# A change to a kernel

A Trainium2 kernel in raw Bass. Each change is traced through the code before it is run; then its result is given, and at the end why.

## The inputs

From the reference program:

~~~python
kernel_name = 'mk_vit_tower_cls_d1_tok_img1024_r4_7347ae'
~~~

The reference program's inputs, by name, type and shape:

~~~text
x: float32 [16, 3, 112, 112]
cls_tok: float32 [1, 1, 256]
L0_tok_W: float32 [256, 768]
L0_attn_Wq: float32 [256, 256]
L0_attn_bq: float32 [256]
L0_attn_Wk: float32 [256, 256]
L0_attn_bk: float32 [256]
L0_attn_Wv: float32 [256, 256]
L0_attn_bv: float32 [256]
L0_attn_Wo: float32 [256, 256]
L0_attn_bo: float32 [256]
L0_ffn_gate_w: float32 [16, 256]
L0_ffn_w_gate: float32 [16, 256, 128]
L0_ffn_w_up: float32 [16, 256, 128]
L0_ffn_w_down: float32 [16, 128, 256]
L0_ffn_ws_gate: float32 [256, 128]
L0_ffn_ws_up: float32 [256, 128]
L0_ffn_ws_down: float32 [128, 256]
~~~

## The kernel

This version passes the check below. Parts that the changes do not touch are left out, as marked.

~~~python
from contextlib import ExitStack
import concourse.bass as bass
from concourse import mybir
F32 = mybir.dt.float32
BF16 = mybir.dt.bfloat16
ALU = mybir.AluOpType
ACT = mybir.ActivationFunctionType
AX = mybir.AxisListType
P = 128
BATCH = 16
SEQ = 50
DIM = 256
KD = DIM // P
HEADS = 16
HD = DIM // HEADS
TILES = BATCH // 2
TT = 2 * SEQ
SECOND = 64
ROWS = SECOND + SEQ
TOKENS = BATCH * SEQ
PATCH_IN = 768
KP = PATCH_IN // P
EXPERTS = 16
NEXP = EXPERTS + 1
FF = 128
WEXP = KD * 2 * FF + DIM
PAIRS = HEADS // 2
GROUPS = P // (2 * HD)
VCOL = 2 * HD + 2
# ... lines 30 to 40 stand in the diff
        def sem(name):
            return ctx.enter_context(nc.semaphore(name))
        bank = [ctx.enter_context(nc.psum_tensor(f"bank{i}", [P, 512], F32)) for i in range(4)]
        score_ps = ctx.enter_context(nc.psum_tensor("score_ps", [P, GROUPS, 512], F32))
        xp = sb("xp", [P, TILES, KP * TT])
        wp = sb("wp", [P, KP, DIM])
        cls = sb("cls", [TT, DIM])
        wq = sb("wq", [P, KD, DIM])
        wk = sb("wk", [P, KD, DIM])
        wv = sb("wv", [P, KD, DIM])
        wo = sb("wo", [P, KD, DIM])
        bias = sb("bias", [P, 6])
        bo = sb("bo", [TT, DIM])
        wexp = sb("wexp", [P, NEXP * WEXP])
        wroute = sb("wroute", [P, KD, EXPERTS])
        rope = sb("rope", [P, 2, SEQ])
        ident = sb("ident", [P, P])
# ... lines 58 to 62 left out
        vmask = sb("vmask", [TT, DIM])
        iota = sb("iota", [TT, EXPERTS])
        power = sb("power", [TT, 1])
        h = sb("h", [TT, TILES, DIM])
        hb = sb("hb", [TT, TILES, DIM])
        stats = sb("stats", [TT, 6])
        mv = sb("mv", [TT, 2 * TILES, 2])
        ve = sb("ve", [TT, 2 * TILES])
        rstd = sb("rstd", [TT, 2 * TILES])
        hln = sb("hln", [TT, 2, DIM])
        hlnT = sb("hlnT", [P, KD, TILES, TT])
        hlnD = sb("hlnD", [P, KD, BATCH, 2, SEQ])
        qb = sb("qb", [P, 2, HALF])
        qc = sb("qc", [P, 2, HALF])
        qs = sb("qs", [P, 2, HALF])
        qr = sb("qr", [P, 2, HALF])
        kf = sb("kf", [P, 2, HALF])
        qT = sb("qT", [P, KD, TILES, TT])
        kM = sb("kM", [P, KD, 2, TILES, TT])
        vbd = sb("vbd", [TT, BATCH, PAIRS, VCOL])
        spare = xp[0:ROWS, :, :].rearrange("p t d -> p (t d)")
        shifted = spare[:, 0:2 * HEADS * SEQ].rearrange("p (n s) -> p n s", n=2)
        probs = spare[:, 2 * HEADS * SEQ:4 * HEADS * SEQ].rearrange("p (n s) -> p n s", n=2)
        probsT = sb("probsT", [TT, 2, PAIRS, ROWS])
        mx = sb("mx", [ROWS, HEADS])
# ... lines 88 to 103 stand in the diff
        cls_in = sem("cls_in")
        ident_in = sem("ident_in")
        wqk_in = sem("wqk_in")
        wvo_in = sem("wvo_in")
        ones_in = sem("ones_in")
        wexp_in = sem("wexp_in")
        tok_done = sem("tok_done")
        h_ready = sem("h_ready")
        hb_ready = sem("hb_ready")
        dve_step = sem("dve_step")
        ve_ready = sem("ve_ready")
        rstd_ready = sem("rstd_ready")
        hln_ready = sem("hln_ready")
        lnT_done = sem("lnT_done")
        hlnT_ready = sem("hlnT_ready")
        hlnD_ready = sem("hlnD_ready")
        proj_done = sem("proj_done")
        qb_ready = sem("qb_ready")
        qc_ready = sem("qc_ready")
        rope_done = sem("rope_done")
        kM_ready = sem("kM_ready")
        v_done = sem("v_done")
        v_ready = sem("v_ready")
        mask_ready = sem("mask_ready")
        s_done = sem("s_done")
        shift_done = sem("shift_done")
        exp_done = sem("exp_done")
        pt_done = sem("pt_done")
        ptev_act = sem("ptev_act")
        ptev_dve = sem("ptev_dve")
        o_done = sem("o_done")
        o_ready = sem("o_ready")
        ot_done = sem("ot_done")
        attnT_ready = sem("attnT_ready")
        wo_done = sem("wo_done")
# ... lines 139 to 154 stand in the diff
        @block.sync
        def _(sp):
            sp.dma_start(wp[:, :, :], w_patch).then_inc(wp_in, 16)
            for t in range(TILES):
                sp.dma_start(xp[:, t, :], x_patches[:, t, :]).then_inc(x_in[t], 16)
                if t == 0:
                    sp.dma_start(cls[:, :], cls_rows).then_inc(cls_in, 16)
                    sp.dma_start(power[:, :], c_power).then_inc(cls_in, 16)
                    sp.dma_start(ident[:, :], c_ident).then_inc(ident_in, 16)
            sp.dma_start(wq[:, :, :], w_q).then_inc(wqk_in, 16)
            sp.dma_start(wk[:, :, :], w_k).then_inc(wqk_in, 16)
            sp.dma_start(bias[:, :], biases).then_inc(small_in, 16)
            sp.dma_start(bo[:, :], bo_row.partition_broadcast(TT)).then_inc(small_in, 16)
            sp.dma_start(wroute[:, :, :], w_route).then_inc(small_in, 16)
            sp.dma_start(rope[:, :, :], c_rope).then_inc(small_in, 16)
            sp.dma_start(mask_f[:, :], c_mask).then_inc(small_in, 16)
            sp.dma_start(spread_f[:, :], c_spread).then_inc(small_in, 16)
            sp.dma_start(kmask[:, :], c_kmask).then_inc(small_in, 16)
            sp.dma_start(vmask[:, :], c_vmask).then_inc(small_in, 16)
            sp.dma_start(iota[:, :], c_iota).then_inc(small_in, 16)
            sp.dma_start(wv[:, :, :], w_v).then_inc(wvo_in, 16)
# ... lines 176 to 188 stand in the diff
                nc.gpsimd.tensor_tensor(rstd[:, n:n + 1], ve[:, n:n + 1], power[:, :], ALU.pow).then_inc(rstd_ready, 1)
            pool.wait_ge(small_in, 16 * 9)
            pool.wait_ge(h_ready, TILES)
            for t in range(TILES):
                nc.gpsimd.tensor_tensor(hb[:, t, :], h[:, t, :], bo[:, :], ALU.add).then_inc(hb_ready, 1)
            for j in range(8):
                pool.wait_ge(qb_ready, j + 1)
                cos = rope[:, 0:1, :].to_broadcast([P, HALF // SEQ, SEQ])
                nc.gpsimd.tensor_tensor(qc[:, j % 2, :].rearrange("p (b s) -> p b s", s=SEQ),
                                        qb[:, j % 2, :].rearrange("p (b s) -> p b s", s=SEQ),
                                        cos, ALU.mult).then_inc(qc_ready, 1)
# ... lines 200 to 205 stand in the diff
                act.wait_ge(lnT_done, t + 1)
                for c in range(KD):
                    src = lnT_ps[t % 2][:, c * TT:(c + 1) * TT].rearrange("p (b o s) -> p b o s", b=2, o=1)
                    nc.scalar.copy(hlnD[:, c, 2 * t:2 * t + 2, :, :],
                                   src.to_broadcast([P, 2, 2, SEQ])).then_inc(hlnD_ready, 1)
            act.wait_ge(small_in, 16 * 9)
            def mask_keys(j):
                half, c = j // 4, (j % 4) // 2
                act.wait_ge(rope_done, j + 1)
                for i in range(2):
                    dst = kM[:, c, i, half * HALF_TILES:(half + 1) * HALF_TILES, :].rearrange("p t s -> p (t s)")
                    nc.scalar.activation(dst, kf[:, (j // 2) % 2, :], ACT.Copy,
                                         scale=kmask[:, i:i + 1]).then_inc(kM_ready, 1)
            for j in range(8):
                act.wait_ge(proj_done, j + 1)
                if j >= 2:
                    act.wait_ge(rope_done, j - 1)
                nc.scalar.activation(qb[:, j % 2, :], bank[j % 2][:, 0:HALF], ACT.Identity,
# ... lines 224 to 233 left out
            for t in range(TILES):
                if t + 1 < TILES:
                    exponentials(t + 1)
                act.wait_ge(pt_done, 2 * t + 1)
                if t >= 2:
                    act.wait_ge(o_done, t - 1)
                nc.scalar.copy(probsT[:, t % 2, 0:GROUPS, :],
                               bank[0][0:TT, 0:GROUPS * ROWS].rearrange("p (n q) -> p n q", n=GROUPS)).then_inc(ptev_act, 1)
                act.wait_ge(ot_done, t + 1)
                for c in range(KD):
                    src = bank[3][:, c * ROWS:c * ROWS + ROWS]
                    for b in range(2):
                        nc.scalar.activation(attnT[:, c, t, b * SEQ:(b + 1) * SEQ],
                                             src[:, b * SECOND:b * SECOND + SEQ], ACT.Identity,
                                             bias=bias[:, 4 + c:5 + c]).then_inc(attnT_ready, 1)
            for t in range(TILES):
                act.wait_ge(lnT_done, TILES + t + 1)
                nc.scalar.copy(hlnT[:, :, t, :],
                               lnT_ps[t % 2][:, 0:KD * TT].rearrange("p (c s) -> p c s", c=KD)).then_inc(hlnT_ready, 1)
# ... lines 253 to 271 stand in the diff
            def in_order(instruction):
                steps[0] += 1
                instruction.then_inc(dve_step, 1)
                dve.wait_ge(dve_step, steps[0])
            def statistics(n, rows):
                in_order(nc.vector.bn_stats(stats[:, :], rows))
                in_order(nc.vector.bn_aggr(mv[:, n, :], stats[:, :]))
# ... lines 279 to 287 stand in the diff
                if t < TILES:
                    dve.wait_ge(tok_done, t + 1)
                    nc.vector.tensor_tensor(h[:, t, :], bank[t % 2][0:TT, 0:DIM], cls[:, :], ALU.add).then_inc(h_ready, 1)
                    dve.wait_ge(h_ready, t + 1)
                    statistics(t, h[:, t, :])
                if t >= 1:
                    normalise(t - 1, t - 1)
            dve.wait_ge(small_in, 16 * 9)
            nc.vector.tensor_copy(mask[:, :], mask_f[:, :]).then_inc(mask_ready, 1)
            nc.vector.tensor_copy(spread[:, :], spread_f[:, :]).then_inc(mask_ready, 1)
            for j in range(8):
                half, c, keys = j // 4, (j % 4) // 2, j % 2
                dve.wait_ge(qb_ready, j + 1)
                in_order(nc.vector.stream_shuffle(qs[:, j % 2, :], qb[:, j % 2, :], SWAP))
                sine = rope[:, 1:2, :].to_broadcast([P, HALF // SEQ, SEQ])
                in_order(nc.vector.tensor_tensor(qr[:, j % 2, :].rearrange("p (b s) -> p b s", s=SEQ),
                                                 qs[:, j % 2, :].rearrange("p (b s) -> p b s", s=SEQ),
                                                 sine, ALU.mult))
# ... lines 306 to 310 left out
                else:
                    dst = qT[:, c, half * HALF_TILES:(half + 1) * HALF_TILES, :].rearrange("p t s -> p (t s)")
                nc.vector.tensor_tensor(dst, qc[:, j % 2, :], qr[:, j % 2, :], ALU.add).then_inc(rope_done, 1)
            for b in range(BATCH):
                dve.wait_ge(v_done, b + 1)
                nc.vector.tensor_tensor(vbd[:, b, :, 0:2 * HD],
                                        bank[2 + b % 2][0:TT, 0:DIM].rearrange("p (n d) -> p n d", n=PAIRS),
                                        vmask[:, :].rearrange("p (n d) -> p n d", n=PAIRS), ALU.mult).then_inc(v_ready, 1)
            def shift(t):
                dve.wait_ge(s_done, t + 1)
                in_order(nc.vector.tensor_reduce(mx[:, :].rearrange("p (g s) -> p g s", g=GROUPS), tile_scores(),
                                                 AX.X, ALU.max))
                if t >= 2:
                    dve.wait_ge(exp_done, t - 1)
                nc.vector.tensor_tensor(
                    shifted[:, t % 2, :].rearrange("p (g s k) -> p g s k", g=GROUPS, k=SEQ), tile_scores(),
                    mx[:, :].rearrange("p (g s o) -> p g s o", g=GROUPS, o=1).to_broadcast([ROWS, GROUPS, 4, SEQ]),
                    ALU.subtract).then_inc(shift_done, 1)
            shift(0)
            for t in range(TILES):
# ... lines 331 to 335 left out
                nc.vector.tensor_copy(probsT[:, t % 2, GROUPS:PAIRS, :],
                                      bank[1][0:TT, 0:GROUPS * ROWS].rearrange("p (n q) -> p n q", n=GROUPS)).then_inc(ptev_dve, 1)
                dve.wait_ge(o_done, t + 1)
                outs = bank[2][0:ROWS, 0:PAIRS * VCOL].rearrange("p (n v) -> p n v", v=VCOL)
                in_order(nc.vector.reciprocal(rinv[:, :].rearrange("p (n i) -> p n i", i=2), outs[:, :, 2 * HD:VCOL]))
                if t >= 2:
                    dve.wait_ge(ot_done, t - 1)
                nc.vector.tensor_tensor(
                    attn[:, t % 2, :].rearrange("p (n i d) -> p n i d", i=2, d=HD),
                    outs[:, :, 0:2 * HD].rearrange("p n (i d) -> p n i d", i=2),
                    rinv[:, :].rearrange("p (n i o) -> p n i o", i=2, o=1).to_broadcast([ROWS, PAIRS, 2, HD]),
                    ALU.mult).then_inc(o_ready, 1)
            dve.wait_ge(hb_ready, TILES)
            for t in range(TILES + 1):
                if t < TILES:
                    dve.wait_ge(wo_done, t + 1)
                    nc.vector.tensor_tensor(h[:, t, :], bank[t % 2][0:TT, 0:DIM], hb[:, t, :], ALU.add).then_inc(h2_ready, 1)
                    dve.wait_ge(h2_ready, t + 1)
                    statistics(TILES + t, h[:, t, :])
                if t >= 1:
                    normalise(TILES + t - 1, t - 1)
            dve.wait_ge(gexp_ready, 1)
            in_order(nc.vector.tensor_scalar_add(ge[:, :, :], ge[:, :, :], 1.0))
            in_order(nc.vector.reciprocal(gs[:, :, :], ge[:, :, :]))
            wide = [TT, TILES, EXPERTS]
            def column(i):
                return top[:, i, :].rearrange("p (t o) -> p t o", o=1).to_broadcast(wide)
            iotas = iota[:, :].rearrange("p (o e) -> p o e", o=1).to_broadcast(wide)
            def choose(i, onehot):
                in_order(nc.vector.tensor_reduce(top[:, i, :], gs[:, :, :], AX.X, ALU.max))
                in_order(nc.vector.tensor_tensor(rtmp[:, :, :], gs[:, :, :], column(i), ALU.is_equal))
                in_order(nc.vector.tensor_tensor(rtmp[:, :, :], rtmp[:, :, :], iotas, ALU.mult))
                in_order(nc.vector.tensor_reduce(top[:, i + 2, :], rtmp[:, :, :], AX.X, ALU.min))
                in_order(nc.vector.tensor_tensor(onehot[:, :, :], iotas, column(i + 2), ALU.is_equal))
# ... lines 370 to 400 stand in the diff
                t = n % TILES
                pe.wait_ge(hln_ready, n + 1)
                if n >= TILES + 2:
# ... lines 404 to 411 stand in the diff
            pe.wait_ge(ident_in, 16)
            for t in range(TILES + 2):
                if t < TILES:
                    pe.wait_ge(x_in[t], 16)
                    if t >= 2:
                        pe.wait_ge(h_ready, t - 1)
                    for k in range(KP):
                        last = nc.tensor.matmul(bank[t % 2][0:TT, 0:DIM], xp[:, t, k * TT:(k + 1) * TT], wp[:, k, :],
                                                start=(k == 0), stop=(k == KP - 1))
                    last.then_inc(tok_done, 1)
                if t >= 2:
                    transposes(t - 2)
            pe.wait_ge(wqk_in, 32)
            pe.wait_ge(h_ready, TILES)
            pe.wait_ge(hlnD_ready, KD * TILES)
            for j in range(8):
                half, c, w = j // 4, (j % 4) // 2, (wq, wk)[j % 2]
                if j >= 2:
                    pe.wait_ge(qb_ready, j - 1)
                for k in range(KD):
                    last = nc.tensor.matmul(bank[j % 2][:, 0:HALF], w[:, k, c * P:(c + 1) * P],
                                            hlnD[:, k, 2 * half * HALF_TILES:2 * (half + 1) * HALF_TILES, 0, :],
                                            start=(k == 0), stop=(k == KD - 1))
                last.then_inc(proj_done, 1)
            pe.wait_ge(wvo_in, 32)
            for b in range(BATCH):
                if b >= 2:
                    pe.wait_ge(v_ready, b - 1)
                for k in range(KD):
                    last = nc.tensor.matmul(bank[2 + b % 2][0:TT, 0:DIM], hlnD[:, k, b, :, :], wv[:, k, :],
                                            start=(k == 0), stop=(k == KD - 1))
                last.then_inc(v_done, 1)
# ... lines 444 to 446 left out
            def scores(t):
                if t >= 1:
                    pe.wait_ge(shift_done, t)
                for g in range(GROUPS):
                    nc.tensor.matmul(score_ps[0:ROWS, g, 0:4 * SEQ], spread[:, :], mask[:, :],
                                     start=True, stop=False, skip_group_check=True)
                for c in range(KD):
                    for b in range(2):
                        for g in range(GROUPS):
                            rows = slice(2 * HD * g, 2 * HD * (g + 1))
                            last = nc.tensor.matmul(
                                score_ps[b * SECOND:b * SECOND + SEQ, g, c * 2 * SEQ:(c + 1) * 2 * SEQ],
                                qT[rows, c, t, b * SEQ:(b + 1) * SEQ], kM[rows, c, :, t, b * SEQ:(b + 1) * SEQ],
                                start=False, stop=True, skip_group_check=True)
                last.then_inc(s_done, 1)
# ... lines 462 to 464 left out
            for t in range(TILES):
# ... lines 466 to 468 left out
                for c in range(KD):
                    if t >= 1:
                        pe.wait_ge((ptev_act, ptev_dve)[c], t)
                    for g in range(GROUPS):
                        col = (g * KD + c) * 2 * SEQ
                        last = nc.tensor.transpose(bank[c][0:TT, g * ROWS:(g + 1) * ROWS],
                                                   probs[:, t % 2, col:col + 2 * SEQ], ident[0:ROWS, 0:ROWS])
                    last.then_inc(pt_done, 1)
# ... lines 477 to 480 left out
                for b in range(2):
                    width = SECOND if b == 0 else SEQ
                    for n in range(PAIRS):
                        last = nc.tensor.matmul(bank[2][b * SECOND:b * SECOND + width, n * VCOL:(n + 1) * VCOL],
                                                probsT[:, t % 2, n, b * SECOND:b * SECOND + width],
                                                vbd[:, 2 * t + b, n, :], start=True, stop=True)
                last.then_inc(o_done, 1)
# ... lines 488 to 490 left out
                for c in range(KD):
                    last = nc.tensor.transpose(bank[3][:, c * ROWS:(c + 1) * ROWS], attn[:, t % 2, c * P:(c + 1) * P],
                                               ident[0:ROWS, 0:ROWS])
                last.then_inc(ot_done, 1)
            def gate(t):
                pe.wait_ge(hlnT_ready, t + 1)
                for k in range(KD):
                    last = nc.tensor.matmul(score_ps[0:TT, 0, t * EXPERTS:(t + 1) * EXPERTS], hlnT[:, k, t, :],
                                            wroute[:, k, :], start=(k == 0), stop=(k == KD - 1))
                last.then_inc(gate_done, 1)
            pe.wait_ge(attnT_ready, 4 * TILES)
            for t in range(TILES + 3):
                if t < TILES:
                    if t >= 2:
                        pe.wait_ge(h2_ready, t - 1)
                    for k in range(KD):
                        last = nc.tensor.matmul(bank[t % 2][0:TT, 0:DIM], attnT[:, k, t, :], wo[:, k, :],
                                                start=(k == 0), stop=(k == KD - 1))
                    last.then_inc(wo_done, 1)
                if 2 <= t < TILES + 2:
                    transposes(TILES + t - 2)
# ... lines 512 to 545 stand in the diff
        return np.asarray(inputs[name])
    x = f("x")
    side = x.shape[2] // 16
    patches = x.reshape(BATCH, 3, side, 16, side, 16).transpose(0, 2, 4, 1, 3, 5).reshape(BATCH, SEQ - 1, PATCH_IN)
    rows = np.zeros((BATCH, SEQ, PATCH_IN), np.float32)
    rows[:, 1:] = patches
    x_patches = rows.reshape(TILES, TT, KP, P).transpose(3, 0, 2, 1).reshape(P, TILES, KP * TT)
    w_patch = f("L0_tok_W").T.reshape(KP, P, DIM).transpose(1, 0, 2)
    cls_rows = np.zeros((TT, DIM), np.float32)
    cls_rows[[0, SEQ]] = f("cls_tok").reshape(DIM)
    def projection(name):
        return f(name).T.reshape(KD, P, DIM).transpose(1, 0, 2)
    bq, bk, bv = (f(f"L0_attn_b{n}").reshape(KD, P) for n in "qkv")
    biases = np.stack([bq[0], bk[0], bq[1], bk[1], bv[0], bv[1]], axis=1)
    gate = np.concatenate([f("L0_ffn_w_gate"), f("L0_ffn_ws_gate")[None]]).reshape(NEXP, KD, P, FF)
    up = np.concatenate([f("L0_ffn_w_up"), f("L0_ffn_ws_up")[None]]).reshape(NEXP, KD, P, FF)
    down = np.concatenate([f("L0_ffn_w_down"), f("L0_ffn_ws_down")[None]])
    both = np.concatenate([gate, up], axis=3).transpose(2, 0, 1, 3).reshape(P, NEXP, KD * 2 * FF)
    w_experts = np.concatenate([both, down.transpose(1, 0, 2)], axis=2).reshape(P, NEXP * WEXP)
    w_route = f("L0_ffn_gate_w").T.reshape(KD, P, EXPERTS).transpose(1, 0, 2)
    inv = (np.float32(1.0) / np.power(np.float32(10000.0), np.arange(0, HD, 2, dtype=np.float32) / np.float32(HD))).astype(np.float32)
    angle = np.outer(np.arange(SEQ, dtype=np.float32), inv).astype(np.float32)
    angle = np.concatenate([angle, angle], axis=1)
    sign = np.where(np.arange(HD) < HD // 2, -1.0, 1.0).astype(np.float32)
    c_rope = np.stack([np.tile(np.cos(angle).T, (P // HD, 1)), np.tile((np.sin(angle) * sign).T, (P // HD, 1))], axis=1)
    later = np.arange(SEQ)[None, :] > np.arange(SEQ)[:, None]
    c_mask = np.tile(np.where(later, -1e30, 0.0), (1, 4))
    c_spread = np.zeros((SEQ, ROWS))
    c_spread[np.arange(SEQ), np.arange(SEQ)] = 1.0
    c_spread[np.arange(SEQ), SECOND + np.arange(SEQ)] = 1.0
    of_head = (np.arange(P) // HD) % 2
    c_kmask = np.stack([of_head == 0, of_head == 1], axis=1) * HD ** -0.5
    second_half = np.arange(TT) >= SEQ
    c_vmask = (second_half[:, None] == ((np.arange(DIM) // HD) % 2 == 1)[None, :]) * 1.0
# ... lines 580 to 592 stand in the diff
    import concourse.bacc as bacc
    from concourse.bass_utils import run_bass_kernel_spmd
# ... lines 595 to 600 stand in the diff
    return result.results[0]["out"].reshape(BATCH, SEQ, DIM)
~~~

## The check

Each version is built for the chip and then run in the instruction-level simulator with its race detector on. The run must end, and the outputs must be finite and agree with the reference within bounds. A version can fail by a data race, a semaphore race, a deadlock, NaN or inf, wrong values, a read of memory that it has not written, or a refusal by the build. The simulator fills memory that was never written with NaN and refuses most reads of bytes that still belong to an earlier tile.

## Change 1, to the kernel above

~~~diff
--- before.py
+++ after.py
@@ -30,11 +30,15 @@
 HALF_TILES = TILES // 2
 HALF = HALF_TILES * TT
 EPS = 1e-5
-LN_COUNT = DIM
+SLOTS = 2 * TOKENS
+BLOCKS = (SLOTS - EXPERTS) // P + EXPERTS
+UNROLL = 4
+STORE = 5
+FULL = TOKENS // P + 1
 SWAP = [(i // HD) * HD + (i + HD // 2) % HD for i in range(32)]
 def vit_block(nc, x_patches, w_patch, cls_rows, w_q, w_k, w_v, w_o, biases, bo_row,
               w_experts, w_route, c_rope, c_ident, c_mask, c_spread, c_kmask, c_vmask, c_ones,
-              c_iota, c_power, out):
+              c_iota, c_power, c_before, c_limits, sorted_x, sorted_y, out):
     with ExitStack() as ctx:
         def sb(name, shape, dt=F32):
             return ctx.enter_context(nc.sbuf_tensor(name, shape, dt))
@@ -88,16 +92,38 @@
         rinv = sb("rinv", [ROWS, HEADS])
         attn = sb("attn", [ROWS, 2, DIM])
         attnT = sb("attnT", [P, KD, TILES, TT])
-        sg = sb("sg", [TT, 2, FF])
-        act_rows = sb("act_rows", [TT, 2, FF])
-        actT = sb("actT", [P, 2, TT])
+        keys_space = kM[:, :, :, :, :].rearrange("p c i t s -> p (c i t s)")
+        hrows = keys_space[0:TT, 0:TILES * DIM].rearrange("p (t d) -> p t d", t=TILES)
+        xr = keys_space[:, TILES * DIM:TILES * DIM + UNROLL * DIM].rearrange("p (t d) -> p t d", t=UNROLL)
+        query_space = qT[:, :, :, :].rearrange("p c t s -> p (c t s)")
+        yr = query_space[:, 0:UNROLL * DIM].rearrange("p (t d) -> p t d", t=UNROLL)
+        xT = query_space[:, UNROLL * DIM:(UNROLL + 2) * DIM].rearrange("p (n d) -> p n d", n=2)
+        gathered = vbd[:, :, :, :].rearrange("p b n v -> p (b n v)")[:, 0:2 * TILES * DIM].rearrange(
+            "p (t i d) -> p t i d", t=TILES, i=2)
+        values_space = hlnD[:, :, :, :, :].rearrange("p c b i s -> p (c b i s)")
+        sg_shared = values_space[:, 0:TOKENS].rearrange("p (n s) -> p n s", n=2)
+        act_shared = values_space[:, TOKENS:2 * TOKENS].rearrange("p (n s) -> p n s", n=2)
+        sg = sb("sg", [P, 2, FF])
+        act_rows = sb("act_rows", [P, 2, FF])
+        actT = sb("actT", [P, 2, P])
+        zero = sb("zero", [P, DIM])
+        before = sb("before", [TT, TT])
+        ones = sb("ones", [TT, P])
+        limits = sb("limits", [P, FULL + BLOCKS])
+        chosen = sb("chosen", [TT, TILES, EXPERTS])
+        begun = sb("begun", [P, EXPERTS, FULL])
+        blocks = sb("blocks", [P, 3, EXPERTS])
+        until = sb("until", [1, BLOCKS, EXPERTS])
+        owner = sb("owner", [1, BLOCKS])
+        owner_i = sb("owner_i", [1, BLOCKS], mybir.dt.int32)
+        slot = sb("slot", [TT, 2, TILES])
+        slot_i = sb("slot_i", [TT, 2, TILES], mybir.dt.int32)
         ge = sb("ge", [TT, TILES, EXPERTS])
         gs = sb("gs", [TT, TILES, EXPERTS])
         one1 = sb("one1", [TT, TILES, EXPERTS])
         one2 = sb("one2", [TT, TILES, EXPERTS])
         rtmp = sb("rtmp", [TT, TILES, EXPERTS])
         top = sb("top", [TT, 8, TILES])
-        route = sb("route", [TT, TILES, NEXP])
         x_in = [sem(f"x_in{t}") for t in range(TILES)]
         wp_in = sem("wp_in")
         small_in = sem("small_in")
@@ -139,16 +165,47 @@
         h2_ready = sem("h2_ready")
         gate_done = sem("gate_done")
         gexp_ready = sem("gexp_ready")
-        route_ready = sem("route_ready")
+        table_in = sem("table_in")
+        zero_ready = sem("zero_ready")
+        sorted_zeroed = sem("sorted_zeroed")
+        chosen_ready = sem("chosen_ready")
+        ranks_done = sem("ranks_done")
+        slots_ready = sem("slots_ready")
+        owner_ready = sem("owner_ready")
+        scattered = sem("scattered")
+        gu_shared = sem("gu_shared")
+        silu_shared = sem("silu_shared")
+        act_shared_ready = sem("act_shared_ready")
+        y_shared = sem("y_shared")
+        shared_added = sem("shared_added")
+        xr_in = [sem(f"xr_in{n}") for n in range(UNROLL)]
+        xT_done = sem("xT_done")
+        xT_ready = sem("xT_ready")
         gu_done = sem("gu_done")
         silu_ready = sem("silu_ready")
         act_ready = sem("act_ready")
         actT_done = sem("actT_done")
         actT_ready = sem("actT_ready")
         y_done = sem("y_done")
+        y_ready = sem("y_ready")
+        y_out = [sem(f"y_out{n}") for n in range(UNROLL)]
+        gathered_in = [sem(f"gathered_in{t}") for t in range(TILES)]
         acc_ready = sem("acc_ready")
         out_done = sem("out_done")
         block = ctx.enter_context(nc.Block())
+        ranks_ps = score_ps[:, 1, 0:(TILES + 1) * EXPERTS].rearrange("p (t e) -> p t e", e=EXPERTS)
+        def in_blocks(engine, step):
+            for m in range(2 * UNROLL):
+                step(m // UNROLL, m, m % UNROLL, m)
+            with engine.Fori(2, BLOCKS // UNROLL) as i:
+                for n in range(UNROLL):
+                    step(i, i * UNROLL + n, n, None)
+            for m in range(BLOCKS, BLOCKS + STORE + 1):
+                step(m // UNROLL, m, m % UNROLL, m)
+        def runs(known, stage):
+            return known is None or stage <= known < BLOCKS + stage
+        def later_than(known, stage, back):
+            return known is None or known - stage >= back
         lnT_ps = [bank[2], bank[3]]
         def tile_scores():
             return score_ps[0:ROWS, :, 0:4 * SEQ].rearrange("p g (s k) -> p g s k", k=SEQ)
@@ -176,13 +233,32 @@
             sp.dma_start(wo[:, :, :], w_o).then_inc(wvo_in, 16)
             sp.dma_start(vbd[:, :, :, 2 * HD:VCOL],
                          c_ones.rearrange("p (b n j) -> p b n j", b=BATCH, n=PAIRS)).then_inc(ones_in, 16)
+            sp.dma_start(before[:, :], c_before).then_inc(table_in, 16)
+            sp.dma_start(limits[:, :], c_limits.partition_broadcast(P)).then_inc(table_in, 16)
+            sp.wait_ge(zero_ready, 1)
+            sp.dma_start(sorted_x.rearrange("(n p) d -> p n d", p=P),
+                         zero[:, :].rearrange("p (o d) -> p o d", o=1).to_broadcast([P, BLOCKS, DIM])).then_inc(sorted_zeroed, 16)
             sp.dma_start(wexp[:, :], w_experts).then_inc(wexp_in, 16)
-            for t in range(TILES):
-                sp.wait_ge(acc_ready, (NEXP - 1) * TILES + t + 1)
+            sp.wait_ge(scattered, 16 * 2 * TILES)
+            def step(i, m, n, known):
+                if runs(known, 0):
+                    if later_than(known, 0, UNROLL):
+                        sp.wait_ge(xT_done, m - UNROLL + 1)
+                    sp.dma_start(xr[:, n, :], sorted_x[bass.ds(m * P, P), :]).then_inc(xr_in[n], 16)
+                if runs(known, STORE):
+                    u = m - STORE
+                    sp.wait_ge(y_ready, u + 1)
+                    s = (n - STORE) % UNROLL
+                    sp.dma_start(sorted_y[bass.ds(u * P, P), :], yr[:, s, :]).then_inc(y_out[s], 16)
+            in_blocks(sp, step)
+            for t in range(TILES):
+                sp.wait_ge(acc_ready, 2 * (t + 1))
                 sp.dma_start(out[t * TT:(t + 1) * TT, :], h[:, t, :]).then_inc(out_done, 16)
             sp.wait_ge(out_done, 16 * TILES)
         @block.gpsimd
         def _(pool):
+            nc.gpsimd.memset(zero[:, :], 0.0).then_inc(zero_ready, 1)
+            nc.gpsimd.memset(ones[:, :], 1.0).then_inc(zero_ready, 1)
             pool.wait_ge(cls_in, 32)
             for n in range(TILES):
                 pool.wait_ge(ve_ready, n + 1)
@@ -200,6 +276,21 @@
             for n in range(TILES, 2 * TILES):
                 pool.wait_ge(ve_ready, n + 1)
                 nc.gpsimd.tensor_tensor(rstd[:, n:n + 1], ve[:, n:n + 1], power[:, :], ALU.pow).then_inc(rstd_ready, 1)
+            pool.wait_ge(sorted_zeroed, 16)
+            pool.wait_ge(slots_ready, 1)
+            pool.wait_ge(hln_ready, 2 * TILES)
+            for t in range(TILES):
+                for i in range(2):
+                    nc.gpsimd.indirect_dma_start(
+                        out=sorted_x, out_offset=bass.IndirectOffsetOnAxis(slot_i[:, i, t:t + 1], 0),
+                        in_=hrows[:, t, :], in_offset=None).then_inc(scattered, 16)
+            for n in range(UNROLL):
+                pool.wait_ge(y_out[n], 16 * (BLOCKS // UNROLL))
+            for t in range(TILES):
+                for i in range(2):
+                    nc.gpsimd.indirect_dma_start(
+                        out=gathered[:, t, i, :], out_offset=None, in_=sorted_y,
+                        in_offset=bass.IndirectOffsetOnAxis(slot_i[:, i, t:t + 1], 0)).then_inc(gathered_in[t], 16)
         @block.scalar
         def _(act):
             for t in range(TILES):
@@ -253,19 +344,24 @@
             act.wait_ge(gate_done, TILES)
             nc.scalar.activation(ge[:, :, :].rearrange("p t e -> p (t e)"), score_ps[0:TT, 0, 0:TILES * EXPERTS],
                                  ACT.Exp, scale=-1.0).then_inc(gexp_ready, 1)
-            with act.Fori(0, NEXP) as e:
-                for t in range(TILES + 1):
-                    if t < TILES:
-                        act.wait_ge(gu_done, e * TILES + (t + 1))
-                        if t >= 2:
-                            act.wait_ge(act_ready, e * TILES + (t - 1))
-                        nc.scalar.activation(sg[:, t % 2, :], bank[t % 2][0:TT, 0:FF], ACT.Silu).then_inc(silu_ready, 1)
-                    if t >= 1:
-                        u = t - 1
-                        act.wait_ge(actT_done, e * TILES + (u + 1))
-                        if u >= 2:
-                            act.wait_ge(y_done, e * TILES + (u - 1))
-                        nc.scalar.copy(actT[:, u % 2, :], bank[2 + u % 2][:, 0:TT]).then_inc(actT_ready, 1)
+            for half in range(2):
+                act.wait_ge(gu_shared, half + 1)
+                nc.scalar.activation(sg_shared[:, half, :], bank[2 * half][:, 0:HALF], ACT.Silu).then_inc(silu_shared, 1)
+            def step(i, m, n, known):
+                if runs(known, 1):
+                    j = m - 1
+                    act.wait_ge(gu_done, j + 1)
+                    if later_than(known, 1, 2):
+                        act.wait_ge(act_ready, j - 1)
+                    nc.scalar.activation(sg[:, (n - 1) % 2, :], bank[2 + (n - 1) % 2][:, 0:FF],
+                                         ACT.Silu).then_inc(silu_ready, 1)
+                if runs(known, 2):
+                    j = m - 2
+                    act.wait_ge(actT_done, j + 1)
+                    if later_than(known, 2, 2):
+                        act.wait_ge(y_done, j - 1)
+                    nc.scalar.copy(actT[:, n % 2, :], score_ps[:, n % 2, 0:P]).then_inc(actT_ready, 1)
+            in_blocks(act, step)
         @block.vector
         def _(dve):
             steps = [0]
@@ -279,9 +375,10 @@
                 nc.vector.tensor_scalar_add(ve[:, n:n + 1], mv[:, n, 1:2], EPS).then_inc(ve_ready, 1)
             def normalise(n, t):
                 dve.wait_ge(rstd_ready, n + 1)
-                if n >= 2:
+                if 2 <= n < TILES:
                     dve.wait_ge(lnT_done, n - 1)
-                nc.vector.tensor_scalar(hln[:, t % 2, :], h[:, t, :], mv[:, n, 0:1], rstd[:, n:n + 1],
+                rows = hln[:, t % 2, :] if n < TILES else hrows[:, t, :]
+                nc.vector.tensor_scalar(rows, h[:, t, :], mv[:, n, 0:1], rstd[:, n:n + 1],
                                         ALU.subtract, ALU.mult).then_inc(hln_ready, 1)
             dve.wait_ge(cls_in, 32)
             for t in range(TILES + 1):
@@ -370,31 +467,76 @@
             choose(0, one1)
             in_order(nc.vector.scalar_tensor_tensor(gs[:, :, :], one1[:, :, :], -4.0, gs[:, :, :], ALU.mult, ALU.add))
             choose(1, one2)
+            nc.vector.tensor_tensor(chosen[:, :, :], one1[:, :, :], one2[:, :, :], ALU.add).then_inc(chosen_ready, 1)
             in_order(nc.vector.tensor_tensor(top[:, 4, :], top[:, 0, :], top[:, 1, :], ALU.add))
             in_order(nc.vector.tensor_scalar_add(top[:, 4, :], top[:, 4, :], 1e-20))
             in_order(nc.vector.reciprocal(top[:, 5, :], top[:, 4, :]))
             for i in range(2):
                 in_order(nc.vector.tensor_tensor(top[:, 6 + i, :], top[:, i, :], top[:, 5, :], ALU.mult))
                 in_order(nc.vector.tensor_scalar_mul(top[:, 6 + i, :], top[:, 6 + i, :], 2.5))
-            in_order(nc.vector.tensor_tensor(one1[:, :, :], one1[:, :, :], column(6), ALU.mult))
-            in_order(nc.vector.tensor_tensor(one2[:, :, :], one2[:, :, :], column(7), ALU.mult))
-            nc.vector.memset(route[:, :, EXPERTS:NEXP], 1.0).then_inc(route_ready, 1)
-            nc.vector.tensor_tensor(route[:, :, 0:EXPERTS], one1[:, :, :], one2[:, :, :], ALU.add).then_inc(route_ready, 1)
-            dve.wait_ge(route_ready, 2)
-            with dve.Fori(0, NEXP) as e:
-                for t in range(TILES + 2):
-                    if t < TILES:
-                        dve.wait_ge(silu_ready, e * TILES + (t + 1))
-                        if t >= 2:
-                            dve.wait_ge(actT_done, e * TILES + (t - 1))
-                        nc.vector.tensor_tensor(act_rows[:, t % 2, :], sg[:, t % 2, :], bank[t % 2][0:TT, FF:2 * FF],
-                                                ALU.mult).then_inc(act_ready, 1)
-                    if t >= 2:
-                        u = t - 2
-                        dve.wait_ge(y_done, e * TILES + (u + 1))
-                        weight = route[:, u, bass.ds(e, 1)]
-                        nc.vector.scalar_tensor_tensor(h[:, u, :], score_ps[0:TT, u % 2, 0:DIM], weight, h[:, u, :],
-                                                       ALU.mult, ALU.add).then_inc(acc_ready, 1)
+            def shared_product(half):
+                dve.wait_ge(silu_shared, half + 1)
+                nc.vector.tensor_tensor(act_shared[:, half, :], sg_shared[:, half, :], bank[2 * half + 1][:, 0:HALF],
+                                        ALU.mult).then_inc(act_shared_ready, 1)
+            shared_product(0)
+            dve.wait_ge(ranks_done, 1)
+            dve.wait_ge(table_in, 32)
+            begun_shape = [P, EXPERTS, FULL]
+            totals = ranks_ps[:, TILES, :].rearrange("p (e o) -> p e o", o=1).to_broadcast(begun_shape)
+            multiples = limits[:, 0:FULL].rearrange("p (o k) -> p o k", o=1).to_broadcast(begun_shape)
+            in_order(nc.vector.tensor_tensor(begun[:, :, :], totals, multiples, ALU.is_gt))
+            in_order(nc.vector.tensor_reduce(blocks[:, 0, :], begun[:, :, :], AX.X, ALU.add))
+            in_order(nc.vector.tensor_tensor_scan(blocks[:, 1, :], blocks[:, 0, :], blocks[:, 0, :], 0.0,
+                                                  ALU.add, ALU.bypass))
+            in_order(nc.vector.tensor_tensor(blocks[:, 2, :], blocks[:, 1, :], blocks[:, 0, :], ALU.subtract))
+            in_order(nc.vector.tensor_scalar_mul(blocks[:, 2, :], blocks[:, 2, :], float(P)))
+            starts = blocks[0:TT, 2, :].rearrange("p (o e) -> p o e", o=1).to_broadcast(wide)
+            in_order(nc.vector.tensor_tensor(rtmp[:, :, :], ranks_ps[0:TT, 0:TILES, :], starts, ALU.add))
+            for i, onehot in enumerate((one1, one2)):
+                in_order(nc.vector.tensor_tensor(onehot[:, :, :], onehot[:, :, :], rtmp[:, :, :], ALU.mult))
+                in_order(nc.vector.tensor_reduce(slot[:, i, :], onehot[:, :, :], AX.X, ALU.add))
+            nc.vector.tensor_copy(slot_i[:, :, :], slot[:, :, :]).then_inc(slots_ready, 1)
+            until_shape = [1, BLOCKS, EXPERTS]
+            in_order(nc.vector.tensor_tensor(
+                until[:, :, :], blocks[0:1, 1, :].rearrange("p (o e) -> p o e", o=1).to_broadcast(until_shape),
+                limits[0:1, FULL:FULL + BLOCKS].rearrange("p (b o) -> p b o", o=1).to_broadcast(until_shape), ALU.is_le))
+            in_order(nc.vector.tensor_reduce(owner[:, :], until[:, :, :], AX.X, ALU.add))
+            in_order(nc.vector.tensor_scalar(owner[:, :], owner[:, :], float(EXPERTS - 1), float(WEXP), ALU.min, ALU.mult))
+            nc.vector.tensor_copy(owner_i[:, :], owner[:, :]).then_inc(owner_ready, 1)
+            shared_product(1)
+            for t in range(TILES):
+                dve.wait_ge(y_shared, t + 1)
+                nc.vector.tensor_tensor(h[:, t, :], score_ps[0:TT, 2 + t % 2, 0:DIM], h[:, t, :],
+                                        ALU.add).then_inc(shared_added, 1)
+            def step(i, m, n, known):
+                if runs(known, 0):
+                    dve.wait_ge(xT_done, m + 1)
+                    if later_than(known, 0, 2):
+                        dve.wait_ge(gu_done, m - 1)
+                    nc.vector.tensor_copy(xT[:, n % 2, :], bank[n % 2][:, 0:DIM]).then_inc(xT_ready, 1)
+                if runs(known, 1):
+                    j = m - 1
+                    dve.wait_ge(silu_ready, j + 1)
+                    if later_than(known, 1, 2):
+                        dve.wait_ge(actT_done, j - 1)
+                    nc.vector.tensor_tensor(act_rows[:, (n - 1) % 2, :], sg[:, (n - 1) % 2, :],
+                                            bank[2 + (n - 1) % 2][:, FF:2 * FF], ALU.mult).then_inc(act_ready, 1)
+                if runs(known, 3):
+                    j = m - 3
+                    s = (n - 3) % UNROLL
+                    dve.wait_ge(y_done, j + 1)
+                    uses = i if n >= 3 else i - 1
+                    if later_than(known, 3, UNROLL):
+                        dve.wait_ge(y_out[s], 16 * uses)
+                    nc.vector.tensor_copy(yr[:, s, :], score_ps[:, 2 + (n - 3) % 2, 0:DIM]).then_inc(y_ready, 1)
+            in_blocks(dve, step)
+            for t in range(TILES):
+                dve.wait_ge(gathered_in[t], 32)
+                for i in range(2):
+                    if i:
+                        dve.wait_ge(acc_ready, 2 * t + 1)
+                    nc.vector.scalar_tensor_tensor(h[:, t, :], gathered[:, t, i, :], top[:, 6 + i, t:t + 1], h[:, t, :],
+                                                   ALU.mult, ALU.add).then_inc(acc_ready, 1)
         @block.tensor
         def _(pe):
             def transposes(n):
@@ -404,8 +546,9 @@
                     pe.wait_ge(hlnT_ready, n - TILES - 1)
                 elif 2 <= n < TILES:
                     pe.wait_ge(hlnD_ready, KD * (n - 1))
+                rows = hln[:, t % 2, :] if n < TILES else hrows[:, t, :]
                 for c in range(KD):
-                    last = nc.tensor.transpose(lnT_ps[t % 2][:, c * TT:(c + 1) * TT], hln[:, t % 2, c * P:(c + 1) * P],
+                    last = nc.tensor.transpose(lnT_ps[t % 2][:, c * TT:(c + 1) * TT], rows[:, c * P:(c + 1) * P],
                                                ident[0:TT, 0:TT])
                 last.then_inc(lnT_done, 1)
             pe.wait_ge(wp_in, 16)
@@ -512,34 +655,76 @@
                 if t >= 3:
                     gate(t - 3)
             pe.wait_ge(wexp_in, 16)
-            pe.wait_ge(gexp_ready, 1)
             pe.wait_ge(h2_ready, TILES)
-            with pe.Fori(0, NEXP) as e:
-                for t in range(TILES + 2):
-                    if t < TILES:
-                        if t >= 2:
-                            pe.wait_ge(act_ready, e * TILES + (t - 1))
-                        for k in range(KD):
-                            last = nc.tensor.matmul(bank[t % 2][0:TT, 0:2 * FF], hlnT[:, k, t, :],
-                                                    wexp[:, bass.ds(e * WEXP + k * 2 * FF, 2 * FF)],
-                                                    start=(k == 0), stop=(k == KD - 1))
-                        last.then_inc(gu_done, 1)
-                    if 1 <= t < TILES + 1:
-                        u = t - 1
-                        pe.wait_ge(act_ready, e * TILES + (u + 1))
-                        if u >= 2:
-                            pe.wait_ge(actT_ready, e * TILES + (u - 1))
-                        nc.tensor.transpose(bank[2 + u % 2][:, 0:TT], act_rows[:, u % 2, :],
-                                            ident[0:TT, 0:TT]).then_inc(actT_done, 1)
-                    if t >= 2:
-                        u = t - 2
-                        pe.wait_ge(actT_ready, e * TILES + (u + 1))
-                        if u >= 2:
-                            pe.wait_ge(acc_ready, e * TILES + (u - 1))
-                        nc.tensor.matmul(score_ps[0:TT, u % 2, 0:DIM], actT[:, u % 2, :],
-                                         wexp[:, bass.ds(e * WEXP + KD * 2 * FF, DIM)],
-                                         start=True, stop=True).then_inc(y_done, 1)
-                pe.wait_ge(acc_ready, e * TILES + TILES)
+            pe.wait_ge(hlnT_ready, TILES)
+            shared = EXPERTS * WEXP
+            for half in range(2):
+                for v in range(2):
+                    for k in range(KD):
+                        at = shared + (2 * k + v) * FF
+                        last = nc.tensor.matmul(bank[2 * half + v][:, 0:HALF], wexp[:, at:at + FF],
+                                                hlnT[:, k, half * HALF_TILES:(half + 1) * HALF_TILES, :],
+                                                start=(k == 0), stop=(k == KD - 1))
+                last.then_inc(gu_shared, 1)
+            pe.wait_ge(chosen_ready, 1)
+            pe.wait_ge(table_in, 32)
+            pe.wait_ge(zero_ready, 2)
+            nc.tensor.matmul(ranks_ps[0:TT, 0:TILES, :], before[:, :], chosen[:, :, :], start=True, stop=False,
+                             skip_group_check=True)
+            for t in range(TILES):
+                n = TILES - t
+                last = nc.tensor.matmul(ranks_ps[:, t + 1:TILES + 1, :], ones[:, :],
+                                        chosen[:, t:t + 1, :].to_broadcast([TT, n, EXPERTS]),
+                                        start=False, stop=(t == TILES - 1), skip_group_check=True)
+            last.then_inc(ranks_done, 1)
+            for t in range(TILES):
+                pe.wait_ge(act_shared_ready, t // HALF_TILES + 1)
+                if t >= 2:
+                    pe.wait_ge(shared_added, t - 1)
+                at = (t % HALF_TILES) * TT
+                nc.tensor.matmul(score_ps[0:TT, 2 + t % 2, 0:DIM], act_shared[:, t // HALF_TILES, at:at + TT],
+                                 wexp[:, shared + KD * 2 * FF:shared + WEXP], start=True, stop=True).then_inc(y_shared, 1)
+            pe.wait_ge(owner_ready, 1)
+            pe.wait_ge(act_shared_ready, 2)
+            pe.wait_ge(shared_added, TILES)
+            def owner_of(j):
+                return pe.value_load(owner_i[0:1, bass.ds(j, 1)], min_val=0, max_val=(EXPERTS - 1) * WEXP)
+            def step(i, m, n, known):
+                if runs(known, 0):
+                    pe.wait_ge(xr_in[n], 16 * (i + 1))
+                    if later_than(known, 0, 2):
+                        pe.wait_ge(xT_ready, m - 1)
+                    for k in range(KD):
+                        last = nc.tensor.transpose(bank[n % 2][:, k * P:(k + 1) * P], xr[:, n, k * P:(k + 1) * P],
+                                                   ident[:, :])
+                    last.then_inc(xT_done, 1)
+                if runs(known, 1):
+                    j = m - 1
+                    at = owner_of(j)
+                    pe.wait_ge(xT_ready, j + 1)
+                    if later_than(known, 1, 2):
+                        pe.wait_ge(act_ready, j - 1)
+                    for k in range(KD):
+                        last = nc.tensor.matmul(bank[2 + (n - 1) % 2][:, 0:2 * FF], xT[:, (n - 1) % 2, k * P:(k + 1) * P],
+                                                wexp[:, bass.ds(at + k * 2 * FF, 2 * FF)],
+                                                start=(k == 0), stop=(k == KD - 1))
+                    last.then_inc(gu_done, 1)
+                if runs(known, 2):
+                    j = m - 2
+                    pe.wait_ge(act_ready, j + 1)
+                    if later_than(known, 2, 2):
+                        pe.wait_ge(actT_ready, j - 1)
+                    nc.tensor.transpose(score_ps[:, n % 2, 0:P], act_rows[:, n % 2, :], ident[:, :]).then_inc(actT_done, 1)
+                if runs(known, 3):
+                    j = m - 3
+                    at = owner_of(j)
+                    pe.wait_ge(actT_ready, j + 1)
+                    if later_than(known, 3, 2):
+                        pe.wait_ge(y_ready, j - 1)
+                    nc.tensor.matmul(score_ps[:, 2 + (n - 3) % 2, 0:DIM], actT[:, (n - 3) % 2, :],
+                                     wexp[:, bass.ds(at + KD * 2 * FF, DIM)],
+                                     start=True, stop=True).then_inc(y_done, 1)
+            in_blocks(pe, step)
 def laid_out(inputs):
     import numpy as np
     def f(name):
@@ -580,13 +765,15 @@
     c_ones = np.tile(np.stack([~second_half, second_half], axis=1) * 1.0, (1, BATCH * PAIRS))
     c_iota = np.tile(np.arange(EXPERTS) - EXPERTS, (TT, 1))
     c_power = np.full((TT, 1), -0.5)
+    c_before = np.arange(TT)[:, None] < np.arange(TT)[None, :]
+    c_limits = np.concatenate([P * np.arange(FULL), np.arange(BLOCKS)])
     arrays = dict(
         x_patches=x_patches, w_patch=w_patch, cls_rows=cls_rows,
         w_q=projection("L0_attn_Wq"), w_k=projection("L0_attn_Wk"), w_v=projection("L0_attn_Wv"),
         w_o=projection("L0_attn_Wo"), biases=biases, bo_row=f("L0_attn_bo"), w_experts=w_experts, w_route=w_route)
     tables = dict(
         c_rope=c_rope, c_ident=np.eye(P), c_mask=c_mask, c_spread=c_spread, c_kmask=c_kmask, c_vmask=c_vmask,
-        c_ones=c_ones, c_iota=c_iota, c_power=c_power)
+        c_ones=c_ones, c_iota=c_iota, c_power=c_power, c_before=c_before, c_limits=c_limits)
     arrays.update({n: a.astype(np.float32) for n, a in tables.items()})
     return {n: np.ascontiguousarray(a) for n, a in arrays.items()}
 def kernel(**inputs):
@@ -595,6 +782,7 @@
     nc = bacc.Bacc("TRN2", target_bir_lowering=False, num_devices=1)
     arrays = laid_out(inputs)
     args = [nc.dram_tensor(n, a.shape, F32, kind="ExternalInput").ap() for n, a in arrays.items()]
+    args += [nc.dram_tensor(n, (BLOCKS * P, DIM), F32, kind="Internal").ap() for n in ("sorted_x", "sorted_y")]
     out = nc.dram_tensor("out", (TOKENS, DIM), F32, kind="ExternalOutput").ap()
     vit_block(nc, *args, out)
     result = run_bass_kernel_spmd(nc, [arrays], core_ids=[0])
~~~

### Trace

1. Hunks, in order.
 - Constants: SLOTS=1600, BLOCKS=1584//128+16=28, UNROLL=4, STORE=5, FULL=7. LN_COUNT goes, and no printed line uses it.
 - Buffers: hrows and xr lie over kM, yr and xT over qT, gathered over vbd, sg_shared and act_shared over hlnD. New tables are added; route goes.
 - Semaphores are added; `in_blocks`, `runs`, `later_than` and ranks_ps (score_ps bank 1) are defined.
 - SP: zeroes sorted_x, loads blocks, stores blocks.
 - Pool: two memsets, 16 scatters, 16 gathers.
 - ACT: shared Silu, then stages 1 and 2.
 - DVE: second normalise goes to hrows; slot arithmetic, shared add, stages 0, 1, 3, weighted sum.
 - PE: transposes read hrows; shared matmuls, ranks, four block stages.
 - Host: c_before, c_limits, two internal DRAM tensors.

2. Do the views fit? kM holds 3200 floats: hrows 0:2048, xr 2048:3072. qT holds 1600: yr 0:1024, xT 1024:1536. vbd holds 16*8*34=4352, gathered needs 4096. hlnD holds 3200, the shared views use 1600. All are inside.

3. SBUF is near the limit, so bytes per partition are added. xp through ident: 19200+6144+1024+8192+24+1024+52224+128+400+512=88872. The five left-out tensors, all taken as fp32 at the sizes their DMAs imply, are about 2520: 91392. vmask through rstd: 1024+68+16384+280, giving 109148. hln, hlnT, hlnD: 130396. The five q buffers: 146396. qT, kM, vbd: 183004. probsT, mx, rinv, attn, attnT: 198876. sg, act_rows, actT: 201948. zero, before, ones, limits, chosen, begun, blocks: 205176. until 1792, owner pair 224, slots 128: 207320. Router tensors 2560 and top 256: 210136. The Trainium skill gives about 208 KiB usable, 212992 bytes, so roughly 2.8 KB remains. The left-out declarations are one uncertainty.

4. Are old readers of the reused bytes finished? The first hrows write follows `dve.wait_ge(wo_done, t + 1)`. PE issues and completes matmuls in order, so all scores reads of kM and qT and all reads of vbd are past. ACT writes sg_shared after gu_shared, DVE writes act_shared after silu_shared, both after the hlnD reads. xr loads wait for `scattered`, gathers for y_out. Each overlay has an ordered first write.

5. normalise loses its lnT_done wait for n>=8. That wait protected the two-slot hln; hrows has eight slots, each written once, and transposes still wait `hln_ready, n + 1`. The loss is harmless.

6. Shared expert: PE waits h2_ready 8 and hlnT_ready 8, so banks 0 to 3 are evacuated. Outputs are 400 columns, below 512. Weight column shared+(2k+v)*128 matches the host layout of gate then up per k. The removed gexp_ready wait concerned score_ps bank 0, which is next written in stage 2, after chosen_ready, hence after the Exp. That closes.

7. Ranks. The first matmul has start=True on 100 partitions, columns 0:128. By the skill's PSUM page it clears the bank over four quadrants, then sets bits on columns 0:128. The ones matmul for t=0 covers columns 16:144: columns 16:128 add, 128:144 find clear bits and overwrite. For t=7 only 128:144 is added to. Could stale data in partitions 100–127, columns 16:128, be read? The read of those columns is `ranks_ps[0:TT, 0:TILES, :]`; only block 8 is read over 128 partitions, and there the first write overwrote. The stale part stays unread until a transpose overwrites the bank.

8. Slot values: before[k,m]=k<m gives exclusive ranks within a tile, ones adds earlier tiles' counts. begun counts multiples 0,128,..,768 below the total, which is ceil(total/128), at most 7. The scan gives inclusive ends, provided bypass keeps the running sum; the Trainium skill does not say, but the operand order is the plain reading. The most blocks possible is floor((1600+16*127)/128)=28, matching BLOCKS. Slots are unique, so no scatter index repeats. Owner counts ends <= b, is capped at 15, times 768, at most 11520, within wexp and within max_val. Same-engine reads are covered by in_order.

9. Could the loop trips slip? Head m=0..7, Fori i=2..6 covers m=8..27, tail m=28..33; the last store is u=27 at m=32, and m=33 does nothing. At m=8 all later_than conditions are true, as the loop assumes (stage 3 needs m>=7).

10. Slots at m=8, n=0. SP loads slot 0 after xT_done 5, block 4's transpose. PE waits xr_in[0] at 48, the third load. Stage 1, j=7, uses bank 3 and xT slot 1 after act_ready 6, that is block 5's product, itself after its Silu. Stage 2, j=6, uses score bank 0 after actT_ready 5. Stage 3, j=5, uses score bank 3 after y_ready 4. DVE's yr slot is (0-3)%4=1, uses=1: block 1's store at 16. Store u=3 uses slot 3. Every index agrees, and each slot semaphore has one DMA in flight.

11. A cycle? At step m PE needs xT_ready, act_ready and actT_ready from DVE and ACT steps m-1, and y_ready from step m-2. DVE stage 3 of step m needs the store of block m-7, issued by SP at m-2, which needs y_ready of DVE step m-4. SP's load at m needs the transpose of m-4. Every wait points backward or, within the same step, to an engine earlier in the order SP, PE, ACT, DVE. Before the loop, PE's y_shared t=2 waits on shared_added 1, and DVE reaches it after ranks_done and both products, already available. No cycle appears.

12. Bank sharing between engines: ACT Silu reads bank 2/3 before DVE reads it (silu_ready), and PE rewrites only after act_ready. ranks bank 1 is read by DVE before owner_ready, and PE waits owner_ready before stage 2. Banks 2 and 3 of score_ps are released by shared_added 8. These close.

13. DRAM: zeroing completes at sorted_zeroed 16 before scatters; SP waits scattered 256 = 16 DMAs times 16. All 28 sorted_y blocks are stored; Pool waits 112 on each y_out, seven stores each. Gathers wait on no partial count: gathered_in[t] at 32 covers exactly two DMAs. Unused rows of sorted_x are zero, so no NaN enters.

14. Does DVE's `h` read-after-write need a wait? The shared add writes h; PE waits `shared_added, TILES` before blocks and DVE waits xT_done, so the first accumulation is ordered. The second waits acc_ready 2t+1. Output waits 2(t+1). zero_ready has both increments from Pool in FIFO order, SP at 1 needing only the first.

15. Weighing: nothing certain was found. The tightest places are the SBUF total, the scan's bypass, and the race detector's view of the 16 scatters into one DRAM tensor, whose rows are disjoint. The riskiest new access is the block load of sorted_x, closed by `sp.wait_ge(scattered, 16 * 2 * TILES)`. The forecast is a pass.

Verdict before the run: it passes the check (chance of passing: 77 in 100).

### Result

The version read memory that it had not written, or went out of bounds.

~~~text
RuntimeError: Attempt to read data for psum tensor score_ps (id: 5) accessed memory that's partially uninitialized
~~~

## Trying a fix

The message names only `score_ps`; the place is inferred. `ranks_ps` is its bank 1, where earlier score matmuls wrote partitions 0:114. The change's `before` matmul writes 100 partitions, columns 0:128, but sets written bits for whole quadrants, so also for partitions 100:128. The first `ones` matmul, `start=False` over columns 16:144 and 128 partitions, then adds to columns 16:128 of partitions 114:128, never written. The accumulation itself is the read; step 7 looked only for later DVE readers. A repair must start the whole 128 by 144 region before anything accumulates. One matmul of `ones` with the zeroed `zero` does so without SBUF growth. Widening `before` would start only columns 0:128. The printed block stages start all 128 partitions they write, so need no mending.

~~~diff
--- before.py
+++ after.py
@@ -670,5 +670,7 @@
             pe.wait_ge(table_in, 32)
             pe.wait_ge(zero_ready, 2)
-            nc.tensor.matmul(ranks_ps[0:TT, 0:TILES, :], before[:, :], chosen[:, :, :], start=True, stop=False,
+            nc.tensor.matmul(score_ps[:, 1, 0:(TILES + 1) * EXPERTS], ones[:, :], zero[0:TT, 0:(TILES + 1) * EXPERTS],
+                             start=True, stop=False, skip_group_check=True)
+            nc.tensor.matmul(ranks_ps[0:TT, 0:TILES, :], before[:, :], chosen[:, :, :], start=False, stop=False,
                              skip_group_check=True)
             for t in range(TILES):
~~~

The new matmul puts zero in all 144 columns of all 128 partitions, so every rank matmul adds to written data and the sums stay the same. `zero_ready` at 2 already covers both operands, and `zero` has 256 columns. No semaphore count or space total changes. The left risk is a second fault in the block loop, the indirect DMAs or the reused buffers, some of which the failed run may not have reached. Chance of passing: 79 in 100.

The patched version passed the check.

The run confirms that writing bank 1 on 128 partitions before the adds removes the refusal; the patched version was not run on a chip. The patch cures the fault and takes back no part of the change; it adds one matmul. "must start the whole 128 by 144 region" is too strong: in columns 128:144 the bits are clear and the first `ones` matmul overwrites, so columns 0:128 suffice, and a `before` matmul widened to 128 partitions would have started enough.

## Why change 1 failed

By the PSUM page of the Trainium skill, a matmul without the start flag adds wherever the bit is set, and on trn2 that bit is shared by all 32 partitions of a quadrant, whether or not data was stored on each.

Before the change, `scores` was safe: its `spread` matmul started `score_ps[0:ROWS, g, 0:4 * SEQ]`, and every later add stayed inside those rows and columns.

On a chip the stale sums would be harmless: DVE reads columns 0:128 only on `0:TT`, and only columns 128:144, freshly overwritten, on all partitions.

The trace in hindsight. Step 7 went wrong. It saw that "columns 16:128 add" and that partitions 100 to 127 held stale data there, then closed with "The stale part stays unread until a transpose overwrites the bank." The printed code showed the mismatch: `ranks_ps[0:TT, ...]` against `ranks_ps[:, ...]`, with the printed earlier writers of bank 1 stopping at `score_ps[0:ROWS, ...]`.

Step 15 then ranked the SBUF total, the scan and the scatters as the tightest places and left this one out. The loop trips, the slot indices and the semaphore counts of steps 9, 10 and 13 hold on recount.

To carry over. When a `start=False` matmul covers more partitions than the matmuls that set the bits before it in the same quadrant and columns, count the add as a read and check who wrote each of those partitions, even if no engine uses the result.
